# A change to a kernel

A Trainium2 kernel in raw Bass. Each change is traced through the code before it is run; then its result is given, and at the end why.

## The inputs

The reference program's inputs, by name, type and shape:

~~~text
L0_attn_y: float32 [8, 1024, 256]
L0_attn_Wq: float32 [1024, 256]
L0_attn_bq: float32 [1024]
L0_attn_Wk: float32 [1024, 256]
L0_attn_bk: float32 [1024]
L0_attn_Wv: float32 [1024, 256]
L0_attn_bv: float32 [1024]
L0_attn_Wo: float32 [256, 1024]
L0_attn_bo: float32 [256]
L0_ffn_router_w: float32 [64, 256]
L0_ffn_w_gate: float32 [64, 256, 192]
L0_ffn_w_up: float32 [64, 256, 192]
L0_ffn_w_down: float32 [64, 192, 256]
L0_ffn_ws_gate_up: float32 [256, 384]
L0_ffn_ws_down: float32 [192, 256]
~~~

## The kernel

This version passes the check below. Parts that the changes do not touch are left out, as marked.

~~~python
from contextlib import ExitStack
import concourse.bass as bass
from concourse import mybir
F32 = mybir.dt.float32
F32R = mybir.dt.float32r
BF16 = mybir.dt.bfloat16
U32 = mybir.dt.uint32
ALU = mybir.AluOpType
ACT = mybir.ActivationFunctionType
AX = mybir.AxisListType.X
P = 128
B, N, D = 8, 1024, 256
# ... lines 13 to 19 left out
KD = D // P
TILES = T // P
KT = N // P
# ... lines 23 to 29 left out
DMA = 16
def alone(engine, met, *waits):
    waits = [(sem, v if isinstance(v, int) else engine.to_reg(v)) for sem, v in waits]
    engine.wait_ge(*met)
    for sem, value in waits:
        engine.wait_ge(sem, value)
def known(v, least):
    return isinstance(v, int) and v < least
def f32(ap):
    return ap.bitcast(F32)
def norm_stage(nc, ctx, io, keep):
    def sb(name, shape, dt=F32):
        return ctx.enter_context(nc.sbuf_tensor(name, shape, dt))
    def sem(name):
        return ctx.enter_context(nc.semaphore(name))
# ... lines 45 to 52 left out
    xt32 = sb("xt32", [P, 2, KD, HALF])
    values = sb("values", [P, 2, UNIT, HD])
    shared = sb("shared", [P, 2, UNIT, D])
    xt_high = sb("xt_high", [P, 2, KD, HALF], F32R)
    xt_low = sb("xt_low", [P, 2, KD, HALF], F32R)
    wv32 = sb("wv32", [P, KD, HD])
    wv = sb("wv", [P, 2, KD, HD], F32R)
    wqk = sb("wqk", [P, 2, KD, HD], F32R)
    router = sb("router", [P, KD, E])
    ws_gu32 = sb("ws_gu32", [P, KD, 2 * F])
    ws_gu = sb("ws_gu", [P, 2, KD, 2 * F], F32R)
# ... lines 64 to 113 left out
    gu_filled = sem("gu_filled")
# ... lines 115 to 139 left out
    def _(sp):
# ... lines 141 to 146 left out
        def store_weights(n):
            sp.wait_ge(w_high, n + 1)
            sp.wait_ge(w_quarter, 4 * n)
            for part in range(2):
                for k in range(KD):
# ... lines 152 to 163 left out
        def unit(i, par, ahead):
            u = i * 2 + par
            if ahead:
                alone(sp, (x_loaded, DMA), (x_loaded, DMA * (u + 2)), (normed_ready, u + 1))
# ... lines 168 to 170 left out
            def after(sem, per_unit, *wait):
                if known(u, 1):
                    sp.wait_ge(*wait)
                else:
                    alone(sp, (x_loaded, DMA), (sem, DMA * per_unit * u), wait)
# ... lines 176 to 179 left out
            for part, tile in ((HIGH, xt_high), (LOW, xt_low)):
                for k in range(KD):
# ... lines 182 to 195 left out
        def store_shared(i, par):
# ... lines 197 to 199 left out
            else:
                alone(sp, (x_loaded, DMA), (shared_stored, DMA * u), (shared_ready, 2 * u + 2))
# ... lines 202 to 223 left out
        load_weights_of(sp, io, keep, 0, 0)
        load_weights_of(sp, io, keep, 1, 1)
# ... lines 226 to 232 left out
    def _(pool):
# ... lines 234 to 242 left out
        def low_part(v, par):
# ... lines 244 to 246 left out
            for k in range(KD):
# ... lines 248 to 257 left out
        def unit(i, par, more, weights=None):
# ... lines 259 to 310 left out
    def _(act):
# ... lines 312 to 331 left out
        def unit(i, par, more, weights=None):
# ... lines 333 to 340 left out
            def one_plus_exp(c, rows):
                bank = down_ps if c else gate_ps
                act.wait_ge(gu_filled, 2 * u + c + 1)
# ... lines 344 to 399 left out
    def _(dve):
# ... lines 401 to 404 left out
        def linked(start, count):
            def link(ins, standing=False):
                count[0] += 1
                ins.then_inc(vec, 1)
                if standing:
                    alone(dve, (x_loaded, DMA), (vec, start + count[0]))
# ... lines 411 to 505 left out
    def _(pe):
        def transposes(u, par):
# ... lines 508 to 512 left out
            for k in range(KD):
# ... lines 514 to 517 left out
        def values_in(u, par, lo, hi):
            for n in range(lo, hi):
# ... lines 520 to 523 left out
                for j, (tile, part) in enumerate(terms):
                    for k in range(KD):
                        last = nc.tensor.matmul(psum[:, 6 + n % 2, :], tile[:, par, k, t * P:(t + 1) * P],
                                                wv[:, part, k, half * HALF:(half + 1) * HALF],
                                                start=(j == 0 and k == 0), stop=(j == 2 and k == KD - 1))
                last.then_inc(v_filled, 1)
        def gate_up(u, par, c):
# ... lines 531 to 534 left out
            last.then_inc(gu_filled, 1)
        def gate_terms(par, out, col, lo, hi):
            terms = ((HIGH, xt_high), (LOW, xt_high), (HIGH, xt_low))
            for j in range(lo, hi):
                part, tile = terms[j]
                for k in range(KD):
                    last = nc.tensor.matmul(out, ws_gu[:, part, k, col:col + P], tile[:, par, k, :],
                                            start=(j == 0 and k == 0), stop=(j == 2 and k == KD - 1))
            return last
        def route(u, par):
# ... lines 545 to 547 left out
            for t in range(UNIT):
                for k in range(KD):
                    last = nc.tensor.matmul(router_ps[:, t * E:(t + 1) * E], xt32[:, par, k, t * P:(t + 1) * P],
                                            router[:, k, :], start=(k == 0), stop=(k == KD - 1))
            last.then_inc(router_filled, 1)
        def unit(i, par, more):
            u = i * 2 + par
            if known(u, 1):
# ... lines 556 to 561 left out
                last.then_inc(gu_filled, 1)
# ... lines 563 to 596 left out
        pe.wait_ge(ws_low, 1)
        pe.wait_ge(xt_highs, 1)
        unit(0, 0, True)
        unit(0, 1, True)
        with pe.Fori(1, UNITS // 2 - 1) as i:
            unit(i, 0, True)
            unit(i, 1, True)
        unit(UNITS // 2 - 1, 0, True)
        unit(UNITS // 2 - 1, 1, False)
        pe.wait_ge(consts, 9)
        pe.wait_ge(logits_ready, UNITS)
        pe.wait_ge(mask_kept, UNITS)
        for j in range(TILES):
            if j == TILES // 2:
                down(UNITS - 1)
            for n in range(2):
                nc.tensor.matmul(psum[n * TILES:(n + 1) * TILES, 2, 0:E], steps[:, n, TILES - j:2 * TILES - j],
                                 masks[:, j, :], start=(j == 0), stop=(j == TILES - 1))
SLOTS = 4
GROUP = KT // 2
RING = 3
SCORES = 4 * KT
SHUFFLES = 12
QUADS = 4 * SLOTS
ITEMS = ({2: "PJ"}, {2: "PJ", 4: "GU"}, {2: "PJ"}, {2: "PJ", 4: "DN"})
HAS_ITEM = {"PJ": 3, "GU": 1, "DN": 1}
# ... lines 623 to 629 stand in the diff
FIRST_ITEMS = ({2: "PJ"}, {2: "PJ", 5: "GU"}, {2: "PJ"}, {2: "PJ", 4: "DN"})
HALF_PLACED = (12, 6)
HEAD = [(0, (False, True, True, True)), (1, FULL), (2, FULL)]
LOOP0, LOOP1 = 3, NP - 3
TAIL = [(NP - 3, FULL), (NP - 2, (True, True, True, False)), (NP - 1, (True, True, False, False)),
        (NP, (True, False, False, False))]
assert (LOOP1 - LOOP0) % 2 == 0
def run_steps(engine, step):
    for s, flags in HEAD:
        step(s, s % 2, flags)
    with engine.Fori(0, (LOOP1 - LOOP0) // 2) as i:
        for k in range(2):
            step(i * 2 + LOOP0 + k, (LOOP0 + k) % 2, FULL)
    for s, flags in TAIL:
        step(s, s % 2, flags)
def items(s, g):
    return (FIRST_ITEMS if is_step(s, 0) else ITEMS)[g]
def present(name, g, flags):
    return flags[HAS_ITEM[name]]
def is_step(s, n):
    return isinstance(s, int) and s == n
BATCH = 4
PIECES = 4
LAST = NP - 1
def at_most(v, most):
    return min(v, most) if isinstance(v, int) else v
# ... lines 656 to 658 left out
BLOCK = 32
TURNS = P // BLOCK
# ... lines 661 to 682 left out
def load_weights_of(sp, io, keep, p, par):
    hp = p % PAIRS
    sp.dma_start(f32(keep["w_qk"][:, par]), one(io["wqk"], hp, "p w a k c", "(o p) w a k c")
                 ).then_inc(keep["w_loaded"], DMA)
    sp.dma_start(keep["bias"][:, par, :], one(io["bqk"], hp, "p w", "(o p) w")).then_inc(keep["w_loaded"], DMA)
def attention_stage(nc, ctx, io, keep):
    def sb(name, shape, dt=F32):
        return ctx.enter_context(nc.sbuf_tensor(name, shape, dt))
    def sem(name):
        return ctx.enter_context(nc.semaphore(name))
# ... lines 693 to 709 left out
    x_t, w_qk, bias = keep["x_t"], keep["w_qk"], keep["bias"]
# ... lines 711 to 715 left out
    merged = sb("merged", [P, 2, BLOCK], F32R)
    turned = sb("turned", [P, 2, BLOCK], F32R)
    w_gu = sb("w_gu", [P, 2, KD, 2 * F])
# ... lines 719 to 725 left out
    x_turn = sb("x_turn", [P, TURNS, KD, BLOCK])
    x_et = sb("x_et", [P, TURNS, KD, BLOCK])
# ... lines 728 to 765 left out
    y_last = (sem("y_last0"), sem("y_last1"))
    last_first = sem("last_first")
    set_up = sem("set_up")
    ones_row = sem("ones_row")
    standing = sem("standing")
    x_loaded, w_loaded = keep["x_loaded"], keep["w_loaded"]
    v_loaded = sem("v_loaded")
    pj_filled = sem("pj_filled")
    highs_ready = sem("highs_ready")
    lows_ready = sem("lows_ready")
    placed = sem("placed")
    first_placed = (sem("first_placed0"), sem("first_placed1"))
    full_ready = sem("full_ready")
    quad_filled = sem("quad_filled")
    quad_reduced = sem("quad_reduced")
    shift_ready = (sem("shift_ready0"), sem("shift_ready1"))
    shift_placed = (sem("shift_placed0"), sem("shift_placed1"))
    scores_ready = sem("scores_ready")
    probs_ready = sem("probs_ready")
    pv_done = sem("pv_done")
    sums_added = sem("sums_added")
    sum_filled = sem("sum_filled")
    sum_copied = sem("sum_copied")
    recip_ready = sem("recip_ready")
    out_ready = sem("out_ready")
    spread = sem("spread")
# ... lines 792 to 797 stand in the diff
    silu_vec = sem("silu_vec")
    gated = sem("gated")
    hidden_ready = sem("hidden_e_ready")
    dn_filled = sem("dn_e_filled")
    y_weighted = sem("y_weighted")
    experts_loaded = sem("experts_loaded")
    slot_copied = sem("slot_copied")
    counts_loaded = sem("counts_loaded")
    tokens_vec = sem("tokens_vec")
    tokens_ready = sem("tokens_ready")
    tokens_loaded = sem("tokens_loaded")
    scattered = sem("scattered")
    masks, upto, reach = keep["masks"], keep["upto"], keep["reach"]
    slot_f, pad_row, expert_i = keep["slot_f"], keep["pad_row"], keep["expert_i"]
    running, has, earlier = keep["running"], keep["has"], keep["earlier"]
    tile_of, base, scratch, rows = keep["tile_of"], keep["base"], keep["scratch"], keep["rows_sb"]
    halves = [slice(0, TILES), slice(TILES, P)]
    has_ones = sem("has_ones")
    running_ready = sem("running_ready")
    earlier_ready = sem("earlier_ready")
    row_filled = sem("row_filled")
    rows_out = sem("rows_out")
    rows_stored = sem("rows_stored")
    table_filled = sem("table_filled")
    tvec = sem("tvec")
    table_ready = sem("table_ready")
    block = ctx.enter_context(nc.Block())
    @block.tensor
    def _(pe):
# ... lines 827 to 830 left out
        def score(s, par, fin, g, i, h):
            half, kt, j = g // 2, GROUP * (g % 2) + i, 8 * g + 2 * i + h
# ... lines 833 to 837 left out
            if j == 0:
                if known(s, 1):
                    pe.wait_ge(ones_row, 1)
                if is_step(s, 0):
# ... lines 842 to 844 left out
            if is_step(s, 0) and j == 2 * SCORES // 4:
# ... lines 846 to 849 left out
            if g % 2 == 0 and i == 0 and h == 0:
                pe.wait_ge(shift_placed[half], DMA * TURNS * (s + 1))
            nc.tensor.matmul(out, k_rest[0:DK + 1, par, h, keys], q_rest[0:DK + 1, par, half, h, :],
                             start=False, stop=True).then_inc(scores_ready, 1)
        def quad(s, par, flags, q):
            g = q // 2
            fin, att, nxt, prj = flags
            if q == 0:
                pe.wait_ge(highs_ready, 4 * (s + 2))
            if q % 2 == 0:
                if prj:
                    pe.wait_ge(lows_ready, 4 * (s + 2) + g + 1)
                if att and 8 * g + 4 in WORK_TILES:
                    pe.wait_ge(probs_ready, SCORES * s + 8 * g + 5)
                if att and g == 1:
                    pe.wait_ge(gate_ready, s + 1)
                if att and g == 3:
                    pe.wait_ge(y_weighted, s + 1)
            if not known(QUADS * (s + 1) + 2 * q, 1):
                pe.wait_ge(quad_reduced, QUADS * (s + 1) + 2 * q)
            for part in range(2):
                for h in range(2):
                    rows = slice(DK * h, DK * (h + 1))
                    last = nc.tensor.matmul(work[:, 2 * h + part, :], high[rows, 1 - par, 0, q * P:(q + 1) * P],
                                            high[rows, 1 - par, 1, part * HALF:(part + 1) * HALF], start=True, stop=True)
                    if part == 1:
                        last.then_inc(quad_filled, 1)
        def pv(p, par, gg):
# ... lines 878 to 882 left out
            for i in range(GROUP):
                kt = GROUP * (gg % 2) + i
# ... lines 885 to 889 left out
        def add_up(s, par, fin):
            ring_free(s, SUM_PLACE, fin)
            if is_step(s, NP):
                pe.wait_ge(last_first, KT - 1 - LAST_FIRST)
                pe.wait_ge(last_sums, KT - 1 - LAST_SECOND)
            else:
                pe.wait_ge(sums_added, 14 * s)
            for h in range(2):
                for half in range(2):
                    group = slice((2 * h + half) * DK // 2, (2 * h + half + 1) * DK // 2)
                    last = nc.tensor.matmul(ring[SUM_PLACE % RING][group, :], ones[:],
                                            sums1[:, h, :] if half else sums0[:, 1 - par, h, :], start=True, stop=True)
            last.then_inc(sum_filled, 1)
        def item(s, par, flags, g, name):
            fin, att, nxt, prj = flags
            reduced = QUADS * (s + 1) + 4 * g
            if name == "PJ":
                which, half = g % 2, g // 2
                out = work[:, 0, :]
                if known(s, 0) and 4 * (s + 2) + g > 0:
                    pe.wait_ge(lows_ready, 4 * (s + 2) + g)
                if which == 0:
                    pe.wait_ge(x_loaded[half], DMA * x_loads(s + 2))
                if g == 0:
                    pe.wait_ge(w_loaded, 2 * DMA * (s + 3))
                if nxt and not known(reduced - 1, 1):
                    pe.wait_ge(quad_reduced, reduced - 1)
# ... lines 917 to 923 stand in the diff
                        last = nc.tensor.matmul(work[:, 1, c * P:(c + 1) * P], w_gu[:, par, kd, c * P:(c + 1) * P],
                                                x_et[:, :, kd, :], start=(kd == 0), stop=(kd == KD - 1))
                last.then_inc(gu_filled, 1)
            elif name == "DN":
                pe.wait_ge(quad_reduced, at_most(reduced - 1, QUADS * NP))
                pe.wait_ge(hidden_ready, s + 1)
                nc.tensor.matmul(work[:, 1, 0:D], hidden[:, 0:P], w_d0[:, par, :], start=True, stop=False)
                nc.tensor.matmul(work[:, 1, 0:D], hidden[:, P:2 * P], w_d1[:, par, :], start=False, stop=True
                                 ).then_inc(dn_filled, 1)
        def product(out, par, which, half):
            cols = slice(half * HALF, (half + 1) * HALF)
            terms = [(HIGH, HIGH), (LOW, HIGH), (HIGH, LOW)]
            for j, (wp, xp) in enumerate(terms):
                for kd in range(KD):
                    last = nc.tensor.matmul(out, w_qk[:, par, which, wp, kd, :], x_t[:, xp, kd, cols],
                                            start=(j == 0 and kd == 0), stop=(j == 2 and kd == KD - 1))
            last.then_inc(pj_filled, 1)
        def head():
            def first_rows(n):
                if n >= 3:
                    pe.wait_ge(rows_out, n - 2)
                for g in range(4):
                    j = 4 * n + g
                    last = nc.tensor.matmul(psum[:, 1 + n % 3, g * P:(g + 1) * P], flat[:, j * P:(j + 1) * P], upto[:],
                                            start=True, stop=True)
                last.then_inc(row_filled, 1)
            def table(lo, hi):
                pe.wait_ge(earlier_ready, 1)
                pe.wait_ge(full_ready, 4)
# ... lines 953 to 967 left out
            def second_project(g):
                if g >= 2:
                    pe.wait_ge(full_ready, 4 + g - 1)
# ... lines 971 to 981 left out
            pe.wait_ge(full_ready, 4)
# ... lines 983 to 987 left out
            first_quad(2)
            for n in range(6, 8):
                first_rows(n)
            pe.wait_ge(rows_out, 7)
            table(0, E // 4)
            first_quad(3)
            table(E // 4, E // 2)
            pe.wait_ge(set_up, 4)
            pe.wait_ge(rows_out, 8)
            second_project(0)
            pe.wait_ge(highs_ready, 4)
            first_quad(4)
            second_project(1)
            first_quad(5)
            second_project(2)
            first_quad(6)
            second_project(3)
            first_quad(7)
            pe.wait_ge(table_ready, 1)
            pe.wait_ge(full_ready, 8)
        def step(s, par, flags):
            fin, att, nxt, prj = flags
            for g in range(SLOTS):
                for n in range(2 * GROUP):
                    if att:
# ... lines 1013 to 1019 stand in the diff
                if g == 0 and fin:
                    pv(s - 1, 1 - par, SLOTS - 1)
                if is_step(s, NP) and g == 0:
                    add_up(s, par, fin)
                if g > 0 and att:
                    pv(s, par, g - 1)
                if nxt:
                    quad(s, par, flags, 2 * g + 1)
        def tokens(u, par, k):
            out = psum[:, banks[par][k // 2], (k % 2) * D:(k % 2 + 1) * D]
            n = 0
            for batch in range(2):
                for w, o in ((HIGH, HIGH), (LOW, HIGH), (HIGH, LOW)):
                    if k == 0:
                        if o == HIGH and w == HIGH:
                            pe.wait_ge(ot_high, 2 * u + batch + 1)
                        elif o == LOW:
                            pe.wait_ge(ot_low, 2 * u + batch + 1)
                    for h in range(BATCH):
                        last = nc.tensor.matmul(out, ot(par, o, batch)[:, h, k * P:(k + 1) * P],
                                                wo[:, w, batch * BATCH + h, :],
                                                start=(n == 0), stop=(n == 3 * PAIRS - 1))
                        n += 1
            if k % 2:
                last.then_inc(y_filled, 1)
# ... lines 1045 to 1063 left out
    def _(act):
        def item(s, par, g, name):
            if name == "PJ":
                which, half = g % 2, g // 2
                if g == 0 and is_step(s, 0):
# ... lines 1069 to 1072 left out
                act.wait_ge(pj_filled, 4 * (s + 2) + g + 1)
                nc.scalar.activation(high[:, par, which, half * HALF:(half + 1) * HALF], work[:, 0, :],
                                     ACT.Identity, bias=bias[:, par, which:which + 1]).then_inc(highs_ready, 1)
            elif name == "GU":
                act.wait_ge(gu_filled, s + 1)
# ... lines 1078 to 1088 left out
        def head():
# ... lines 1090 to 1094 left out
            def first_high(s, n, g, bank):
                which, half = g % 2, g // 2
                act.wait_ge(pj_filled, 4 * (s + 2) + n + 1)
# ... lines 1098 to 1101 left out
                nc.scalar.activation(full(n), bank, ACT.Identity, bias=bias[:, s % 2, which:which + 1]
                                     ).then_inc(full_ready, 1)
# ... lines 1104 to 1112 left out
        def exp(s, g, i, h):
            kt, j = GROUP * (g % 2) + i, 8 * g + 2 * i + h
            act.wait_ge(scores_ready, SCORES * s + j + 1)
            if h == 0:
# ... lines 1117 to 1119 left out
                if is_step(s, LAST) and g >= 2 and kt > LAST_FIRST:
# ... lines 1121 to 1159 left out
        def step(s, par, flags):
            fin, att, nxt, prj = flags
            for g in range(SLOTS):
                for n in range(2 * GROUP):
                    if att:
                        exp(s, g, n // 2, n % 2)
                    if n in items(s, g) and present(items(s, g)[n], g, flags):
                        item(s, par, g, items(s, g)[n])
                    if is_step(s, LAST - 1) and g >= 2 and n % 4 == 3:
                        split_weights(2 * (g - 2) + n // 4)
                    if is_step(s, LAST) and g >= 2 and n % 2:
# ... lines 1171 to 1173 left out
            if is_step(s, NP):
# ... lines 1175 to 1179 left out
    def _(dve):
        nc.vector.memset(ones[:], 1.0).then_inc(set_up, 1)
        nc.vector.memset(f32(merged[:]), 0.0).then_inc(set_up, 1)
        nc.vector.memset(hidden[:], 0.0).then_inc(set_up, 1)
        nc.vector.memset(w_d1[:], 0.0).then_inc(set_up, 1)
        nc.vector.memset(has[:, 0, :], 1.0).then_inc(has_ones, 1)
        def reduce(s, q):
            for h in range(2):
                dve.wait_ge(quad_filled, QUADS * (s + 1) + 2 * q + h + 1)
                col = GROUP * h + q % GROUP
                nc.vector.tensor_reduce(out=merged[:, q // GROUP, col:col + 1],
                                        in_=work[:, 2 * h:2 * h + 2, :].rearrange("p b c -> p (b c)"),
                                        axis=AX, op=ALU.max, negate=True).then_inc(quad_reduced, 1)
        def low_part(s, par, g):
            which, half = g % 2, g // 2
            bank = work[:, 0, :]
            cols = slice(half * HALF, (half + 1) * HALF)
            if is_step(s, 0) and g == 0:
                dve.wait_ge(lows_ready, 8)
            dve.wait_ge(highs_ready, 4 * (s + 2) + g + 1)
            nc.vector.scalar_tensor_tensor(
                out=low[:, par, which, cols], in0=bank, scalar=bias[:, par, which:which + 1],
                in1=f32(high[:, par, which, cols]), op0=ALU.add, op1=ALU.subtract).then_inc(lows_ready, 1)
        def shift(p, half):
            dve.wait_ge(quad_reduced, QUADS * p + 2 * GROUP * (half + 1))
            if not known(p, 1):
                dve.wait_ge(shift_placed[half], DMA * TURNS * p)
            nc.vector.transpose(f32(turned[:, half, :]), f32(merged[:, half, :])).then_inc(shift_ready[half], 1)
# ... lines 1208 to 1214 stand in the diff
        def filler(s, par, flags, name):
            fin, att, nxt, prj = flags
            if name.startswith("RECIP"):
                n = int(name[-1])
                if not fin:
                    return
                if n == 0:
                    dve.wait_ge(sum_copied, s)
                cols = slice(n * P, (n + 1) * P)
                nc.vector.reciprocal(recip[:, cols], recip[:, cols]).then_inc(recip_ready, 1)
            elif name.startswith("RAW"):
                half = int(name[-1])
                if not (fin if half else att):
                    return
                p = s - half
                dve.wait_ge(pv_done, 4 * p + 2 * half + 2)
                if not known(p, 1):
                    dve.wait_ge(out_stored[half], DMA * p)
                nc.vector.tensor_copy(out_raw[:, half, :], out_ps).then_inc(out_ready, 1)
            elif name.startswith("NORM"):
                half = int(name[-1])
                if not fin:
                    return
                p = s - 1
                dve.wait_ge(spread, DMA * SPREAD * (p + 1))
# ... lines 1240 to 1251 left out
            elif name == "XTURN" and nxt:
                turn_tokens(s + 1, 1 - par)
            elif name.startswith("TOKEN") and nxt:
                e, n = s + 1, int(name[-1])
                if n == 0:
                    dve.wait_ge(counts_loaded, DMA * (s + 2))
                    nc.vector.tensor_scalar(count_rows[:], count_rows[:], keep["rank"][:, bass.ds(e, 1)], None,
                                            ALU.is_le).then_inc(tokens_vec, 1)
                    return
                dve.wait_ge(tokens_vec, 2 * s + 2 + n)
                if n == 1:
                    nc.vector.tensor_reduce(out=n_before[:], in_=count_rows[:], axis=AX, op=ALU.add
                                            ).then_inc(tokens_vec, 1)
                else:
                    if not known(s, 1):
                        dve.wait_ge(scattered, DMA * s)
                    nc.vector.tensor_scalar(token[:, 1 - par:2 - par], n_before[:], keep["valid"][:, bass.ds(e, 1)],
                                            keep["first"][:, bass.ds(e, 1)], ALU.mult, ALU.add
                                            ).then_inc(tokens_ready, 1)
        def step(s, par, flags):
            fin, att, nxt, prj = flags
            for g in range(SLOTS):
                if g == 0 and att:
                    reduce(s - 1, 2 * SLOTS - 1)
                if g > 0 and nxt:
                    reduce(s, 2 * g - 1)
                if g == 0 and att:
                    shift(s, 1)
                if g == 2 and nxt:
                    shift(s + 1, 0)
                for name in FILLERS[g][0] if not (is_step(s, LAST) and g == 2) else ("SILU0", "SILU1", "SILU2", "NORM0"):
# ... lines 1283 to 1296 stand in the diff
                    dve.wait_ge(wo_high, PIECES)
                    nc.vector.tensor_tensor(wo[:, LOW], wo32[:], f32(wo[:, HIGH]), ALU.subtract).then_inc(wo_low, 1)
                if is_step(s, LAST) and g == 3:
                    split_low(0, 0, 0)
                    add_last(LAST_SECOND + 1, KT)
                    split_low(0, 0, 1)
                if is_step(s, NP) and g == 1:
                    split_low(1, 1, 0)
                    split_low(1, 1, 1)
        def add_last(lo, hi):
            for kt in range(lo, hi):
                dve.wait_ge(probs_ready, SCORES * LAST + 16 + 2 * kt + 2)
                if kt == lo:
                    dve.wait_ge(sums_added, 14 * LAST + LAST_FIRST + LAST_SECOND)
                else:
                    dve.wait_ge(last_sums, kt - lo)
                nc.vector.tensor_tensor(sums1[:], sums1[:], probs[:, kt], ALU.add).then_inc(last_sums, 1)
        def add_first():
            total = sums0[:, LAST % 2]
            for kt in range(LAST_FIRST + 1, KT):
                dve.wait_ge(probs_ready, SCORES * LAST + 2 * kt + 2)
                if kt == LAST_FIRST + 1:
                    dve.wait_ge(sums_added, 14 * LAST + LAST_FIRST)
                else:
                    dve.wait_ge(last_first, kt - LAST_FIRST - 1)
                nc.vector.tensor_tensor(total, total, probs[:, kt], ALU.add).then_inc(last_first, 1)
# ... lines 1323 to 1372 left out
        def head():
            nxt = (False, False, True, True)
# ... lines 1375 to 1379 left out
            for q in range(GROUP):
# ... lines 1381 to 1383 left out
            for q in range(GROUP, 2 * GROUP - 1):
                reduce(-1, q)
            for n in range(3):
                filler(-1, 1, nxt, f"TOKEN{n}")
# ... lines 1388 to 1391 left out
    def _(pool):
        nc.gpsimd.memset(count_rows[:], 0.0).then_inc(standing, 1)
        pool.wait_ge(standing, 1)
        nc.gpsimd.memset(f32(k_rest[DK:DK + 1, :, :, :]), 1.0).then_inc(ones_row, 1)
        pool.wait_ge(ones_row, 1)
        def gather_counts(s):
            nc.gpsimd.tensor_copy(count_slot[:], keep["count_row"][:, bass.ds(s + 1, 1)]).then_inc(slot_copied, 1)
            alone(pool, (standing, 1), (slot_copied, s + 2))
# ... lines 1400 to 1402 left out
        def low_of(s, n):
# ... lines 1404 to 1406 left out
            pool.wait_ge(full_ready, 4 * (s + 2) + n + 1)
# ... lines 1408 to 1420 left out
        def step(s, par, flags):
            fin, att, nxt, prj = flags
            if nxt:
                pool.wait_ge(tokens_ready, s + 1)
                gather_counts(s)
            for half in range(2) if att else ():
                for kt in range(1, KT):
                    if (half, kt) == ((0, LAST_FIRST + 1) if is_step(s, LAST) else (1, GROUP - 1)):
# ... lines 1429 to 1434 left out
                    if is_step(s, LAST) and kt > (LAST_SECOND if half else LAST_FIRST):
# ... lines 1436 to 1442 left out
                    else:
                        first = total
                        first_adds = LAST_FIRST if is_step(s, LAST) else KT - 1
# ... lines 1446 to 1449 left out
                if half == 0 and nxt:
                    fetch(s, par)
            if nxt and not att:
                fetch(s, par)
            if att:
                waits = [(y_weighted, s + 1)]
                if not known(s, 1):
                    waits.append((scattered, DMA * s))
                alone(pool, (standing, 1), *waits)
# ... lines 1459 to 1461 left out
        def fetch(s, par):
            alone(pool, (standing, 1), (tokens_ready, s + 2))
# ... lines 1464 to 1476 left out
            with pool.Fori(1, UNITS // 2) as i:
                unit(i * 2, 0)
                unit(i * 2 + 1, 1)
        run_steps(pool, step)
        pool.wait_ge(scattered, DMA * NP)
        output()
    @block.sync
    def _(sp):
        def shift_out(p, par, half):
            if known(p, 1):
                sp.wait_ge(shift_ready[half], p + 1)
            else:
                alone(sp, (standing, 1), (shift_placed[half], DMA * TURNS * p), (shift_ready[half], p + 1))
            for b in range(TURNS):
                to = q_rest[DK:DK + 1, par, half, :, :].rearrange("o h (q b i) -> o (h q) b i", b=TURNS, i=BLOCK)[:, :, b, :]
                sp.dma_start(f32(to), f32(turned[BLOCK * b:BLOCK * b + 2 * GROUP, half, :])
                             ).then_inc(shift_placed[half], DMA)
        def spread_out(p):
            waits = [(recip_ready, 4 * (p + 1))]
            if not known(p, 1):
                waits += [(spread, DMA * SPREAD * p), (out_normed, 2 * p)]
            alone(sp, (standing, 1), *waits)
            for h in range(2):
                for half in range(2):
                    group = slice((2 * h + half) * DK // 2, (2 * h + half + 1) * DK // 2)
# ... lines 1502 to 1516 stand in the diff
            else:
                alone(sp, (standing, 1), (out_stored[half], DMA * p), (out_normed, 2 * p + half + 1))
            sp.dma_start(one(io["ot"][:, :, half * HALF:(half + 1) * HALF], p, "p c", "(o p) c"), out_raw[:, half, :]
                         ).then_inc(out_stored[half], DMA)
        def place_keys(pp, done):
            for h in range(2):
                for to in (slice(0, DK), slice(DK, P)):
                    sp.dma_start(f32(k_full[to, pp, h, :]), f32(high[DK * h:DK * (h + 1), pp, 1, :])
                                 ).then_inc(done, DMA)
        def place_first(half):
            cols = slice(half * HALF, (half + 1) * HALF)
            for h in range(2):
                head_rows = slice(DK * h, DK * (h + 1))
                if half == 0:
                    sp.dma_start(f32(k_rest[0:DK, 0, h, :]), f32(low[head_rows, 0, 1, :])).then_inc(first_placed[0], DMA)
                for dst, to, src in ((q_full[:, 0, h, cols], slice(0, DK), high), (q_full[:, 0, h, cols], slice(DK, P), low),
                                     (q_rest[:, 0, half, h, :], slice(0, DK), high)):
                    sp.dma_start(f32(dst[to]), f32(src[head_rows, 0, 0, cols])).then_inc(first_placed[half], DMA)
        def place(pp):
            place_keys(pp, placed)
            for h in range(2):
                head_rows = slice(DK * h, DK * (h + 1))
                top, bottom = slice(0, DK), slice(DK, P)
                for dst, to, src, which in ((q_full, top, high, 0), (q_full, bottom, low, 0),
                                            (k_rest, top, low, 1)):
                    sp.dma_start(f32(dst[to, pp, h, :]), f32(src[head_rows, pp, which, :])).then_inc(placed, DMA)
                sp.dma_start(f32(q_rest[0:DK, pp, :, h, :]),
                             f32(high[head_rows, pp, 0, :]).rearrange("p (n c) -> p n c", c=HALF)).then_inc(placed, DMA)
        def load_expert(p, pp):
            sp.dma_start(w_gu[:, pp], one(io["w_gu"], p, "(k p) f", "p (o k) f")).then_inc(experts_loaded, DMA)
            sp.dma_start(w_d0[:, pp, :], io["w_down"][bass.ds(p, 1), 0:P, :].rearrange("o p d -> (o p) d")
                         ).then_inc(experts_loaded, DMA)
            if known(p, 1):
                sp.wait_ge(set_up, 4)
            sp.dma_start(w_d1[0:F2, pp, :], io["w_down"][bass.ds(p, 1), P:F, :].rearrange("o p d -> (o p) d")
                         ).then_inc(experts_loaded, DMA)
        def load_values(p, pp):
            sp.dma_start(v_sb[:, pp], one(io["v"], p, "p t c", "(o p) t c")).then_inc(v_loaded, DMA)
        def head():
            load_values(0, 0)
            load_expert(0, 0)
            sp.wait_ge(keep["v_stored"], DMA * UNIT * UNITS)
# ... lines 1559 to 1564 stand in the diff
                             rows[:, 8 * n:8 * n + 8, :]).then_inc(rows_stored, DMA)
            sp.wait_ge(lows_ready, 4)
# ... lines 1567 to 1574 stand in the diff
            p, pp = s + 1, 1 - par
            if is_step(s, LAST - 1):
                sp.wait_ge(lows_ready, 4 * NP)
                sp.dma_start(wo32[:], io["wo"].rearrange("(h p) d -> p h d", p=P)).then_inc(loaded_w, DMA)
                sp.dma_start(bv[:], io["bv"]).then_inc(loaded_b, DMA)
# ... lines 1580 to 1586 stand in the diff
                    waits.append((placed, DMA * SHUFFLES * s))
                if not known(s, 1):
                    waits.append((probs_ready, SCORES * s))
                alone(sp, (standing, 1), *waits)
                place(pp)
            if att and not is_step(s, 0):
                shift_out(s, par, 1)
            if is_step(s, LAST):
                for half in range(2):
                    sp.wait_ge(out_stored[half], DMA * PAIRS)
                sp.wait_ge(placed, DMA * SHUFFLES * LAST)
                sp.wait_ge(quad_filled, QUADS * NP)
                load_output(0, 0, 0)
            if nxt:
                waits = []
                if not known(s, 0):
                    waits.append((experts_loaded, 3 * DMA * (s + 1)))
                if not known(s, 1):
                    waits.append((y_weighted, s))
                alone(sp, (standing, 1), *waits)
                load_expert(p, pp)
            if nxt:
                waits = []
                if not known(s, 0):
                    waits.append((v_loaded, DMA * (s + 1)))
                if not known(s, 1):
                    waits.append((pv_done, 4 * s))
                alone(sp, (standing, 1), *waits)
                load_values(p, pp)
            if is_step(s, NP):
# ... lines 1617 to 1620 left out
            if is_step(s, NP):
# ... lines 1622 to 1624 left out
                sp.wait_ge(scattered, DMA * NP)
                load_rest(0, 0)
            if fin:
                spread_out(s - 1)
            if is_step(s, LAST):
                for n in range(2):
                    sp.wait_ge(ot_loaded[n], DMA)
                load_output(0, 1, 1)
            if is_step(s, NP):
                sp.wait_ge(xm_loaded, 2 * DMA)
                load_rest(1, 1)
                for n in range(2):
                    sp.wait_ge(ot_loaded[n], 3 * DMA)
                sp.wait_ge(ot_low, 4)
                load_output(1, 1, 1)
                sp.wait_ge(xm_loaded, 2 * 2 * DMA)
                sp.wait_ge(rest_ready, 1)
                load_rest(2, 0)
            if loads:
                alone(sp, (standing, 1), (w_loaded, 2 * DMA * (s + 3)), (lows_ready, 4 * (s + 2) + 2),
                      (x_loaded[0], DMA * x_loads(s + 2)))
                load_weights_of(sp, io, keep, s + 3, pp)
                load_tokens(sp, io, keep, s + 3, 0)
            if fin:
                store(s - 1, 0)
            if nxt:
# ... lines 1651 to 1661 stand in the diff
                             io["ot"][bass.ds(b * PAIRS + n * BATCH, BATCH), :, half * HALF:(half + 1) * HALF]
                             .rearrange("h p c -> p h c")).then_inc(ot_loaded[n], DMA)
        def load_rest(u, par):
            sp.dma_start(x_out[:, par], x_v[bass.ds(u, 1)].rearrange(parts)).then_inc(xm_loaded, DMA)
            sp.dma_start(moe_sb[:, par], moe_v[bass.ds(u, 1)].rearrange(parts)).then_inc(xm_loaded, DMA)
        def store_output(v, par):
            waits = [(y_ready, 2 * v + 2)]
            if not known(v, 1):
                waits.append((y_stored, DMA * v))
            alone(sp, (loaded_w, DMA), *waits)
            sp.dma_start(out_v[bass.ds(v, 1)].rearrange(parts), y[:, par]).then_inc(y_stored, DMA)
        def store_last_half(half):
            sp.wait_ge(y_ready, 2 * (UNITS - 1) + half + 1)
            tokens = slice(half * UNIT // 2, (half + 1) * UNIT // 2)
            sp.dma_start(out_v[UNITS - 1:UNITS, :, tokens, :].rearrange(parts), y[:, 1, tokens]
                         ).then_inc(y_last[half], DMA)
        def output():
            def unit(b, u, par):
                alone(sp, (loaded_w, DMA), (ot_loaded[0], DMA * u), (ot_loaded[1], DMA * u), (ot_low, 2 * (u - 1)))
                load_output(b, par, par)
                alone(sp, (loaded_w, DMA), (xm_loaded, 2 * DMA * (u - 1)), (rest_ready, u - 2))
                load_rest(u - 1, 1 - par)
                store_output(u - 4, par)
            unit(2, 4, 0)
            unit(2, 5, 1)
            with sp.Fori(3, B - 1) as b:
                unit(b, b * 2, 0)
                unit(b, b * 2 + 1, 1)
            for half in range(2):
                sp.wait_ge(out_stored[half], DMA * NP)
            unit(B - 1, UNITS - 2, 0)
            unit(B - 1, UNITS - 1, 1)
            sp.wait_ge(xm_loaded, 2 * DMA * (UNITS - 1))
            sp.wait_ge(rest_ready, UNITS - 2)
            load_rest(UNITS - 1, 1)
            for v in range(UNITS - 4, UNITS - 1):
                store_output(v, v % 2)
            for half in range(2):
                store_last_half(half)
            sp.wait_ge(y_stored, DMA * (UNITS - 1))
            for half in range(2):
                sp.wait_ge(y_last[half], DMA)
        head()
        run_steps(sp, step)
        output()
def build(nc, io):
    def dram(name, shape, dt=F32):
        return nc.dram_tensor(name, shape, dt, kind="Internal").ap()
    io["rows"] = dram("rows", [T + C, ROW])
    io["moe"] = dram("moe", [T + C, D])
    io["xt"] = dram("xt", [B, P, 2, KD, N])
    io["v"] = dram("v", [NP, P, KT, P])
# ... lines 1714 to 1719 stand in the diff
            "ident": ctx.enter_context(nc.sbuf_tensor("ident", [P, P], F32)),
        }
        for name in ("rank", "valid", "first"):
            keep[name] = ctx.enter_context(nc.sbuf_tensor(name, [P, E], F32))
        keep["x_t"] = ctx.enter_context(nc.sbuf_tensor("x_t", [P, 2, KD, N], F32R))
        with ExitStack() as over:
            keep["wo32"] = over.enter_context(nc.sbuf_tensor("wo32", [P, PAIRS, D], F32))
        keep["w_qk"] = ctx.enter_context(nc.sbuf_tensor("w_qk", [P, 2, 2, 2, KD, P], F32R))
        keep["bias"] = ctx.enter_context(nc.sbuf_tensor("bias", [P, 2, 2], F32))
        keep["loaded_w"] = ctx.enter_context(nc.semaphore("loaded_w"))
        keep["x_loaded"] = tuple(ctx.enter_context(nc.semaphore(f"xt_loaded{n}")) for n in range(2))
        for name in ("v_stored", "shared_stored"):
            keep[name] = ctx.enter_context(nc.semaphore(name))
        keep["w_loaded"] = ctx.enter_context(nc.semaphore("w_loaded"))
        keep["count_row"] = ctx.enter_context(nc.sbuf_tensor("count_row", [P, E], U32))
        with ExitStack() as mctx:
            def table(name, shape, dt=F32):
                keep[name] = mctx.enter_context(nc.sbuf_tensor(name, shape, dt))
            table("masks", [P, TILES, E], BF16)
            table("upto", [P, P], BF16)
            table("steps", [P, 2, P], BF16)
            table("reach", [P, P])
            table("slot_f", [P, 1])
            table("pad_row", [P, 1])
            table("expert_i", [P, E])
# ... lines 1745 to 1755 left out
def kernel(**inputs):
# ... lines 1757 to 1772 left out
    io, feed = {}, {}
    for name, v in arrays.items():
        v = np.ascontiguousarray(v)
        feed[f"in_{name}"] = v
        io[name] = nc.dram_tensor(f"in_{name}", v.shape, F32, kind="ExternalInput").ap()
    io["out"] = nc.dram_tensor("out_y", (T, D), F32, kind="ExternalOutput").ap()
# ... lines 1779 to 1781 left out
~~~

## The check

Each version is built for the chip and then run in the instruction-level simulator with its race detector on. The run must end, and the outputs must be finite and agree with the reference within bounds. A version can fail by a data race, a semaphore race, a deadlock, NaN or inf, wrong values, a read of memory that it has not written, or a refusal by the build. The simulator fills memory that was never written with NaN and refuses most reads of bytes that still belong to an earlier tile. The race detector takes semaphore waits and drains, with what follows from them, as order. Queue order serves between TensorE's matmuls and transposes, except in the row-tile case below; on another engine it does not order a compute instruction's write after an earlier compute instruction's read, whatever the distance. It also counts as data races, when nothing orders them, two engines on one PSUM bank and 32-partition quadrant, reads included; two matmuls from different row tiles of one tiling mode into one bank and quadrant; and two Pool instructions in which different Q7 cores both read or both write the same 16 partitions, the cores being counted from each operand's start partition. A wait on an engine's compute instruction covers its earlier compute instructions. Most reads of SBUF or PSUM bytes last written under another tensor's name are refused, padding included.

## Change 1, to the kernel above

~~~diff
--- before.py
+++ after.py
@@ -623,7 +623,7 @@
 FILLERS = (((), (), ("RECIP0", "RECIP1")),
            (("RECIP2", "RECIP3"), ("RAW1",), ("TOKEN0", "TOKEN1", "TOKEN2")),
            (("NORM0", "SILU0"), ("SILU1", "SILU2"), ("NORM1",)),
-           ((), ("RAW0",), ("XTURN",)))
+           ((), ("RAW0", "XTURN"), ()))
 FULL = (True, True, True, True)
 FIRST = (1, 3, 0, 2)
 SECOND = (2, 3, 2, 3)
@@ -792,6 +792,7 @@
     out_normed = sem("out_normed")
     out_stored = (sem("out_stored0"), sem("out_stored1"))
     x_turned = sem("x_turned")
+    turns_stored = sem("turns_stored")
     turns_landed = sem("turns_landed")
     gu_filled = sem("gu_e_filled")
     gate_ready = sem("gate_ready")
@@ -917,7 +918,7 @@
                 product(out, par, which, half)
             elif name == "GU":
                 pe.wait_ge(quad_reduced, at_most(reduced - 1, QUADS * NP))
-                pe.wait_ge(turns_landed, DMA * TURNS * TURNS * (s + 1))
+                pe.wait_ge(turns_landed, DMA * TURNS * (s + 1))
                 pe.wait_ge(experts_loaded, 3 * DMA * (s + 1))
                 for c in range(3):
                     for kd in range(KD):
@@ -1013,7 +1014,9 @@
                         score(s, par, fin, g, n // 2, n % 2)
                     if n in items(s, g) and present(items(s, g)[n], g, flags):
                         item(s, par, flags, g, items(s, g)[n])
-                if nxt:
+                    if is_step(s, 0) and g == 0 and n == GROUP + 1:
+                        quad(s, par, flags, 0)
+                if nxt and not (is_step(s, 0) and g == 0):
                     quad(s, par, flags, 2 * g)
                 if g == 0 and fin and not is_step(s, NP):
                     add_up(s, par, fin)
@@ -1208,7 +1211,7 @@
         def turn_tokens(p, par):
             dve.wait_ge(tokens_loaded, DMA * (p + 1))
             if not known(p, 1):
-                dve.wait_ge(turns_landed, DMA * TURNS * TURNS * p)
+                dve.wait_ge(turns_stored, DMA * p)
             for k in range(KD):
                 last = nc.vector.transpose(x_turn[:, :, k, :], x_e[:, par, k * P:(k + 1) * P])
             last.then_inc(x_turned, 1)
@@ -1283,14 +1286,14 @@
                     filler(s, par, flags, name)
                 if prj:
                     low_part(s, par, g)
+                if is_step(s, 0) and g == 0:
+                    turn_tokens(0, 0)
                 for name in FILLERS[g][1] if not (is_step(s, LAST) and g == 2) else ():
                     filler(s, par, flags, name)
                 if is_step(s, LAST) and g == 2:
                     add_first()
                 if nxt:
                     reduce(s, 2 * g)
-                if is_step(s, 0) and g == 0:
-                    turn_tokens(0, 0)
                 for name in FILLERS[g][2]:
                     filler(s, par, flags, name)
                 if is_step(s, LAST) and g == 2:
@@ -1502,15 +1505,21 @@
                     for copy in range(2):
                         to = slice((2 * h + copy) * DK // 2, (2 * h + copy + 1) * DK // 2)
                         sp.dma_start(sum_all[to, half, :], recip[group, :]).then_inc(spread, DMA)
-        def turn_out(p):
+        def turn_store(p):
             waits = [(x_turned, p + 1)]
             if not known(p, 1):
-                waits += [(turns_landed, DMA * TURNS * TURNS * p), (gu_filled, p)]
+                waits.append((turns_landed, DMA * TURNS * p))
             alone(sp, (standing, 1), *waits)
-            for b in range(TURNS):
-                for m in range(TURNS):
-                    sp.dma_start(x_et[BLOCK * m:BLOCK * (m + 1), b], x_turn[BLOCK * b:BLOCK * (b + 1), m]
-                                 ).then_inc(turns_landed, DMA)
+            sp.dma_start(io["turn"].rearrange("b i m x -> (b i) m x"), x_turn[:].rearrange("p m k j -> p m (k j)")
+                         ).then_inc(turns_stored, DMA)
+        def turn_load(p):
+            waits = [(turns_stored, DMA * (p + 1))]
+            if not known(p, 1):
+                waits.append((gu_filled, p))
+            alone(sp, (standing, 1), *waits)
+            for m in range(TURNS):
+                sp.dma_start(x_et[BLOCK * m:BLOCK * (m + 1)].rearrange("i b k j -> i b (k j)"),
+                             io["turn"][:, :, m, :].rearrange("b i x -> i b x")).then_inc(turns_landed, DMA)
         def store(p, half):
             if known(p, 1):
                 sp.wait_ge(out_normed, 2 * p + half + 1)
@@ -1559,6 +1568,8 @@
             sp.wait_ge(keep["shared_stored"], DMA * UNITS)
             sp.wait_ge(highs_ready, 2)
             place_keys(0, first_placed[0])
+            sp.wait_ge(pj_filled, 4)
+            load_weights_of(sp, io, keep, 2, 0)
             for n in range(4):
                 sp.wait_ge(rows_out, 2 * n + 2)
                 sp.dma_start(io["counts"].rearrange("(g r) q -> r g q", r=P)[:, 8 * n:8 * n + 8, :],
@@ -1567,8 +1578,6 @@
             place_first(0)
             shift_out(0, 0, 0)
             place_first(1)
-            sp.wait_ge(pj_filled, 4)
-            load_weights_of(sp, io, keep, 2, 0)
         def step(s, par, flags):
             fin, att, nxt, prj = flags
             loads = prj and not (isinstance(s, int) and s == NP - 3)
@@ -1580,7 +1589,8 @@
                 sp.dma_start(const[:], io["bo"].to_broadcast([P, D])).then_inc(loaded_b, DMA)
             if is_step(s, 0):
                 shift_out(s, par, 1)
-                turn_out(0)
+                turn_store(0)
+                turn_load(0)
             if nxt:
                 waits = [(lows_ready, 4 * (s + 2))]
                 if not known(s, 1):
@@ -1651,11 +1661,13 @@
                 shift_out(s + 1, pp, 0)
             if fin:
                 store(s - 1, 1)
+            if nxt:
+                turn_store(s + 1)
             if loads:
                 alone(sp, (standing, 1), (lows_ready, 4 * (s + 2) + 4), (x_loaded[1], DMA * x_loads(s + 2)))
                 load_tokens(sp, io, keep, s + 3, 1)
             if nxt:
-                turn_out(s + 1)
+                turn_load(s + 1)
         def load_output(b, half, par):
             for n in range(2):
                 sp.dma_start(ot32[par][:, n * BATCH:(n + 1) * BATCH],
@@ -1714,6 +1726,7 @@
     io["wqk"] = dram("wqk_parts", [PAIRS, P, 2, 2, KD, P])
     io["counts"] = dram("counts_rows", [TILES * E, P], BF16)
     io["ot"] = dram("ot", [NP, P, N])
+    io["turn"] = dram("turn", [TURNS, BLOCK, TURNS, KD * BLOCK])
     with ExitStack() as ctx:
         keep = {
             "psum": ctx.enter_context(nc.psum_tensor("psum", [P, 8, HALF], F32)),
~~~

### Trace

1. The hunks, in order.
- FILLERS: `XTURN` moves from `FILLERS[3][2]` to `FILLERS[3][1]`, ahead of `reduce(s, 6)` on VectorE.
- New semaphore `turns_stored`.
- PE `GU`: the wait on `turns_landed` becomes `DMA * TURNS * (s + 1)`.
- PE `step`: at s = 0, g = 0, `quad(0, .., 0)` moves into the score loop at n = GROUP + 1. It writes `work[:, 0..3]`.
- `turn_tokens`: it waits on `turns_stored >= DMA * p` before rewriting `x_turn`.
- DVE `step`: `turn_tokens(0, 0)` moves ahead of `reduce(0, 0)`.
- SP: `turn_out` splits into `turn_store` (`x_turn` to `io["turn"]`) and `turn_load` (`io["turn"]` to `x_et`, 4 DMAs).
- SP `head`: `wait_ge(pj_filled, 4)` and `load_weights_of(.., 2, 0)` move ahead of the `rows_out` loop and of `wait_ge(lows_ready, 4)`. They write `w_qk[:, 0]` and `bias[:, 0, :]`.
- SP `step`: new call sites. New DRAM tensor `turn` of shape [4, 32, 4, 256].

2. Constants. N = 1024 gives KT = 8 and GROUP = 4, so n runs 0..7 and the moved quad sits at n = 5. TURNS = 128 / 32 = 4, KD = 2, SCORES = 32, QUADS = 16.

3. Layout through DRAM. The old copy was `x_et[32m + i, b] = x_turn[32b + i, m]`. The store writes `turn[b, i, m, x] = x_turn[32b + i, m, x]` with x = (k j), 64 elements. The declared last dimension is `KD * BLOCK` = 64, so the 256 in step 1 is wrong: the shape is [4, 32, 4, 64]. The load gives `x_et[32m + i, b, x] = turn[b, i, m, x]`, the same mapping. Both SBUF sides keep partitions in dim 0 only, dtypes are F32 on both sides, and the last dimension x is 64 contiguous elements. The store covers all of `turn` before any load.

4. Counts on the new semaphores. One store adds 16, four loads add 64 per p. `turn_store(p)` waits `x_turned >= p + 1` and `turns_landed >= 64p`, so loads of p − 1 have finished reading `turn`. `turn_load(p)` waits `turns_stored >= 16(p + 1)` and `gu_filled >= p`, so GU of step p − 1 has read `x_et`. PE GU at s waits 64(s + 1): s = 0 needs 64, s = 5 needs 384. Could loads of p + 1 fill the count for GU(p)? They issue only after `gu_filled >= p + 1`, so no. `turn_tokens(p)` waits 16p, which is store p − 1; store p needs `x_turned >= p + 1`, which follows that wait. Every wait is a whole count.

5. Cycle at step 0? SP runs `turn_store(0)` after `shift_out(0, par, 1)`; `x_turned` = 1 comes from DVE after `low_part(0, 0, 0)` and `tokens_loaded >= 16`. PE runs PJ at n = 2, quad 0 at n = 5, and GU only at g = 1, n = 5. `low_part` needs `highs_ready >= 9`, which needs PJ at n = 2, which needs `w_loaded >= 96`, issued in SP `head`. `tokens_loaded` for p = 0 comes from Pool lines that are left out. No printed wait closes a loop.

6. The moved quad, s = 0, q = 0. It waits `highs_ready >= 8`, `lows_ready >= 4*2 + 0 + 1 = 9` and `quad_reduced >= 16`. The `lows_ready` wait puts it after DVE's read of `work[:, 0]`, which itself followed ScalarE's read through `highs_ready >= 9`. The wait `probs_ready >= 5` applies if 4 is in `WORK_TILES`; score j = 4 was issued at n = 4, and `exp` of j = 4 follows the ACT item at n = 2, so it can be met. Scores j = 6 and 7 now follow the quad. Do they write `work`? `WORK_TILES` and the choice of `out` in `score` are left out. The test `8 * g + 4 in WORK_TILES` names only j = 4 as the tile guarded.

7. `XTURN` one place earlier in g = 3. `turn_tokens(s + 1)` waits `tokens_loaded >= 16(s + 2)` from `fetch(s)`, which needs `tokens_ready >= s + 2` from TOKEN2 at g = 1 of the same step. SP's `turn_store(s + 1)` follows `store(s - 1, 1)` and precedes the wait `lows_ready >= 4(s + 2) + 4`. DVE reaches XTURN after `low_part(g = 3)` and RAW0, whose `out_stored[0] >= 16s` comes from `store(s - 1, 0)`, earlier on SP. This closes.

8. The moved weight load. It overwrites `w_qk[:, 0]` and `bias[:, 0, :]`, which held p = 0 from the first stage. `pj_filled >= 4` covers the four PE products of p = 0, so `w_qk[:, 0]` is free. Is `bias[:, 0]` free? Its readers are on ScalarE in `first_high`: `bias=bias[:, s % 2, which:which + 1]` with `.then_inc(full_ready, 1)`, each after `act.wait_ge(pj_filled, 4 * (s + 2) + n + 1)`. For s = −2, `s % 2` = 0 and the waits are 1, 2, 3, 4. The n = 3 read of `bias[:, 0, ..]` therefore starts on the same increment, `pj_filled` = 4, that now releases SP's DMA into those bytes.

9. What ordered it before, and what remains. In the old place the load followed `sp.wait_ge(lows_ready, 4)`. `low_of` waits `full_ready >= 4(s + 2) + n + 1`, that is 4 for s = −2, n = 3, so four lows come after the last ScalarE bias read; it also followed the `rows_out` waits up to 8. In the new place the printed SP waits before the load are `v_stored`, `shared_stored`, `highs_ready >= 2`, `pj_filled >= 4` and, in `load_expert(0, 0)`, `set_up >= 4`. The first two belong to the first stage. `highs_ready >= 2` is two of the four highs of p = 0 (PE waits `highs_ready >= 4` only later, before `first_quad(4)`). `FIRST = (1, 3, 0, 2)` lists the key halves (which = 1) first, matching `place_keys` needing only two highs, so the query halves with `bias[:, 0, 0:1]` come third and fourth. Lines 1098 to 1101 and 1104 to 1112, which fix the order of highs against the `full` activations, are left out. The second high does not follow `full(3)` unless ScalarE issues all four `full` activations first, and the early wait for 2 points against that. `pj_filled` is a TensorE increment and says nothing about ScalarE's reads of `bias`. The Trainium skill, "Trainium Architecture — The Big Picture", states that the engines run in parallel and synchronise only through semaphores. The DMA write of `bias[:, 0, :]` and the fourth activation's read have no printed wait between them.

10. `w_loaded`. The new load brings 64 to 96. The loads of p = 0 and 1 must be waited before it is issued, else a wait for 32 or 64 could be met by other increments. PE waits for those values are in left-out lines; `second_project`, which uses p = 1, comes after `pj_filled` = 4. If it waits `w_loaded >= 64` there, that wait is now unordered with the new increments, a possible semaphore race. In the old place `lows_ready >= 4` and `rows_out >= 8` did not clearly follow `second_project(0)` either, so this stays undecided.

11. Weighing. The DRAM turn path, its counts and the moved VectorE work close on printed waits. The moved quad depends on unseen `WORK_TILES`. The bias overwrite lost the `lows_ready >= 4` wait that ordered it, and the detector takes only waits and drains, with what follows from them, as order here, so it should be flagged on any schedule, in `head`, before step 0. The forecast is a data race on `bias[:, 0]` between SP's DMA and ScalarE's `first_high` read, ahead of the possible `w_loaded` race.

Verdict before the run: it fails with a data race (chance of passing: 17 in 100).

### Result

The version failed with a data race.

~~~text
RaceCondition: Single-core race (core 0)
WRITE(bias) without proper synchronization with prior op READ(bias) which is Activation instruction #350, but this WRITE is only synchronized with Activation instructions through #349. The current op is SDMA packets on HWDGE queue of SP (qSPDynamicHW) engines 0,1,2,3,4,5,6,7,8,9,10,11,12,13,14,15 (#225 on engine 0).
Prior Instruction I-5754 : ACT Activation out=[dt.float32@sums0_set+512:[[2048, 128], [1, 512]]] in=[dt.float32@psum_set+1536:[[4096, 128], [1, 512]], dt.float32@bias_set+1:[[4, 128], [1, 1]], 1, 0] func=ActivationFunctionType.Identity  update:S[full_ready]++1
Current Instruction I-8738 :  SP DMACopy out=[dt.float32@bias_set:[[4, 128], [1, 2]]] in=[dt.float32@in_bqk_set+512:[[2, 128], [1, 2]]] queue=qSPDynamicHW mode=Copy oob_is_err=True cce_op=AluOpType.bypass single_packet=False ant_dge_precooked=True  update:S[w_loaded]+=16
~~~

## Trying a fix

Steps 8 and 9 found it: I-8738 writes `bias[:, 0]`, while I-5754, Activation #350, reads `bias_set+1`; the order stops at #349. The repair needs `full_ready >= 4`, which I-5754's semaphore supplies for every `full` read, so the moved load can stay early.

~~~diff
--- before.py
+++ after.py
@@ -1570,4 +1570,5 @@
             place_keys(0, first_placed[0])
             sp.wait_ge(pj_filled, 4)
+            sp.wait_ge(full_ready, 4)
             load_weights_of(sp, io, keep, 2, 0)
             for n in range(4):
~~~

The fourth `full_ready` increment covers ScalarE's earlier bias reads; any high issued before its `full` is covered too, which is likely here. Later increments come from the same engine. No printed wait closes a loop. The first two weight loads share `w_loaded` with no wait between, so TensorE's first wait is likely 64, already ordered before the new load. The moved quad and left-out `WORK_TILES` remain the main risk of a hidden second fault. Chance of passing: 77 in 100.

The patched version passed the check.

The run confirms that `full_ready >= 4` orders the load after every p = 0 `full` read, and that nothing else in the change fails the check; the patched version was not run on a chip. The patch cures the fault. The load, and what SP issues behind it, now also wait for the `full` activations still open; the load stays ahead of the `rows_out` loop. That each high precedes its `full`, and that TensorE's first `w_loaded` wait is 64, are guesses at left-out lines.

## Why change 1 failed

The rule, from the message and from the Trainium skill, "Trainium Architecture — The Big Picture": engines are ordered only by semaphores, so an overwrite needs a wait that covers every reader on another engine. Before the change, `lows_ready >= 4` likely protected the bias, through `low_of`'s wait on `full_ready`; that increment is not printed. On a chip (not run) a late ScalarE would add p = 2's bias to p = 0's projections.

The trace in hindsight. Steps 8 and 9 decided it: `pj_filled` says nothing about ScalarE's reads of `bias`, and the load lost `lows_ready >= 4`. Step 1's "[4, 32, 4, 256]" is false; it is [4, 32, 4, 64], as step 3 corrected. Step 9 named "the fourth activation's read", by its own ordering column 0; the message names a read of column 1, likely the second `full` activation, so the unordered reads start earlier than that one. Step 9 rested on a guessed meaning of `FIRST` and on `low_of`'s unprinted increment; steps 5, 6 and 10 on left-out lines. The patched version keeps the moved quad, the DRAM turn path and the early load, and passes, so the doubts on `WORK_TILES` and `w_loaded` did not come true in the check.

To carry over. When a load that refills a reused slot is moved earlier on its queue, list the waits it has jumped over. For each tensor it writes, check that every engine that reads or writes the old contents is still covered, by one wait or a chain of waits, up to its last such access.
